# A change to a kernel

A Trainium2 kernel in raw Bass. Each change is traced through the code before it is run; then its result is given, and at the end why.

## The inputs

The reference program's inputs, by name, type and shape:

~~~text
x: float32 [16, 1024, 128]
adj: int32 [16, 1024, 1024]
L0_gnn_kernel_1: float32 [128, 256]
L0_gnn_bias_1: float32 [256]
L0_gnn_gamma_1: float32 [256]
L0_gnn_beta_1: float32 [256]
L0_gnn_kernel_2: float32 [256, 128]
L0_gnn_bias_2: float32 [128]
L0_gnn_gamma_2: float32 [128]
L0_gnn_beta_2: float32 [128]
L1_gnn_W: float32 [128, 128]
L1_gnn_a: float32 [256]
L2_gnn_a_0: float32 [128, 1]
L2_gnn_a_1: float32 [128, 1]
L2_gnn_a_2: float32 [128, 1]
L2_gnn_a_3: float32 [128, 1]
L3_gnn_W: float32 [128, 128]
L3_gnn_a: float32 [256, 1]
~~~

## The kernel

This version passes the check below. Parts that the changes do not touch are left out, as marked.

~~~python
import numpy as np
import concourse.bass as bass
from concourse import mybir
from contextlib import ExitStack
def gnn_stack_kernel(nc, x_in, adj, k1, b1, g1, be1, k2, b2, g2, be2,
                     w_l1, a_l1, a2_0, a2_1, a2_2, a2_3, w_l3, a_l3, out):
    fp32, i32 = mybir.dt.float32, mybir.dt.int32
    fp16, bf16, u8 = mybir.dt.float16, mybir.dt.bfloat16, mybir.dt.uint8
    ALU = mybir.AluOpType
    ACT = mybir.ActivationFunctionType
    AXX = mybir.AxisListType.X
    P = 128
# ... lines 13 to 28 left out
    with ctx:
# ... lines 30 to 526 left out
        with ExitStack() as c_ctx:
# ... lines 528 to 580 left out
                S["C", n] = csem(f"C_{n}")
# ... lines 582 to 589 left out
            P_SLOTS = [half(4).rearrange("p a b -> p (a b)"), half(6).rearrange("p a b -> p (a b)")]
# ... lines 591 to 647 left out
            with nc.Block() as block:
                @block.sync
                def _(sp):
# ... lines 651 to 659 left out
                    def run(i, hasC, hasB, hasA, next_q):
# ... lines 661 to 673 left out
                        if hasC:
# ... lines 675 to 699 left out
                def _(pool):
# ... lines 701 to 703 left out
                    def run(i, hasC, hasB, hasA):
# ... lines 705 to 712 left out
                    with pool.Fori(2, B) as i:
                        run(i, True, True, True)
                    run(B, True, True, False)
                @block.vector
                def _(dve):
                    def norm(x, b, src):
                        dve.drain()
                        for t in range(T):
                            nc.vector.bn_stats(st_c[x][:, t, :], src[:, t, :])
                        dve.drain()
                        for t in range(T):
                            nc.vector.bn_aggr(mv_c[x][:, t, :], st_c[x][:, t, :])
                        dve.drain()
                        nc.vector.tensor_scalar(rs_c[x][:, :], mv_c[x][:, :, 1], LN_EPS, None, ALU.add).then_inc(S[x, "var"], 1)
                    def shift(x, b):
                        dve.wait_ge(S[x, "rstd"], b + 1)
                        nc.vector.scalar_tensor_tensor(sf_c[x][:, :], mv_c[x][:, :, 0], -1.0, rs_c[x][:, :], ALU.mult,
                                                       ALU.mult).then_inc(S[x, "shift"], 1)
                    def highest(x, b, slot):
                        dve.wait_ge(S[x, "t_made"], b + 1)
                        nc.vector.reduce_max(top[:, :], P_SLOTS[slot], AXX).then_inc(S[x, "top"], 1)
                    def exponents(x, b, slot):
                        dve.wait_ge(S[x, "cols_made"], b + 1)
                        nc.vector.tensor_copy(cols[:, :, :].rearrange("p t k -> p (t k)"), P_SLOTS[slot][:, 0:2 * T]).then_inc(S[x, "cols"], 1)
                        dve.drain()
                        nc.vector.tensor_scalar(steep_t[x][:, :], cols[:, :, 0], STEEP, None, ALU.mult)
                        nc.vector.tensor_scalar(te[:, :], cols[:, :, 0], top[:, 0:1], None, ALU.subtract)
                        nc.vector.tensor_scalar(us[:, :], cols[:, :, 1], top[:, 0:1], 1.0 - SLOPE, ALU.add, ALU.mult)
                        dve.drain()
                        nc.vector.tensor_scalar(arg[:, 0, :], te[:, :], LOG_X, None, ALU.add)
                        nc.vector.tensor_scalar(arg[:, 1, :], te[:, :], SLOPE, LOG_X, ALU.mult, ALU.add)
                        nc.vector.tensor_scalar(arg[:, 2, :], us[:, :], 0.0, None, ALU.min)
                        nc.vector.tensor_scalar(arg[:, 3, :], us[:, :], -1.0, 0.0, ALU.mult, ALU.min).then_inc(S[x, "args"], 1)
                    def factors(x, b, slot):
                        dve.wait_ge(S[x, "exp"], b + 1)
                        dve.wait_ge(S[x, "wh_made"], b + 1)
                        wh = slot.rearrange("p (t d) -> p t d", t=T)
                        for k in range(2):
                            e = ex[x][:, k, :].unsqueeze(2)
                            nc.vector.tensor_copy(prod[:, k, :, P:PW], e)
                            last = nc.vector.tensor_tensor(prod[:, k, :, 0:P], wh, e.to_broadcast([P, T, P]), ALU.mult)
                            last.then_inc(S[x, "prod"], 1)
                    def low(x, b, k):
                        dve.wait_ge(S[x, "hi"], 2 * b + k + 1)
                        nc.vector.tensor_tensor(fac[x][:, k, :, PW:XW], prod[:, k, :, :], fac[x][:, k, :, 0:PW],
                                                ALU.subtract).then_inc(S[x, "fac"], 1)
                    def make_pos(x, b, j):
                        dve.wait_ge(S[x, "ring"][j % MR], (b * (T // MR) + j // MR + 1) * 16)
                        dve.wait_ge(S[x, "ind"], b * T + j + 1)
                        nc.vector.tensor_tensor(masks[x][:, 0, j, :], masks[x][:, 0, j, :], ring[x][:, j % MR, :],
                                                ALU.min).then_inc(S[x, "pos"], 1)
                    def make_neg(x, b, j):
                        dve.wait_ge(S[x, "pos"], b * T + j + 1)
                        nc.vector.tensor_tensor(masks[x][:, 1, j, :], ring[x][:, j % MR, :], masks[x][:, 0, j, :],
                                                ALU.subtract).then_inc(S[x, "mask"], 1)
                    def gather(x, b, c, q):
                        dve.wait_ge(S[x, "up"], b * T + c + 1)
                        nc.vector.scalar_tensor_tensor(agg[:, c, :], Q_SLOTS[q][:, 1, 0:XW], ex[x][:, 3, c:c + 1], up_part[:, c % 2, :],
                                                       ALU.mult, ALU.add).then_inc(S[x, "agg"], 1)
                    def quotients():
                        dve.drain()
                        nc.vector.tensor_tensor(quo[:, :, :], agg[:, :, 0:PW], agg[:, :, PW:XW], ALU.add)
                        dve.drain()
                        nc.vector.tensor_scalar(rec[:, :].unsqueeze(2), quo[:, :, P:PW], TINY, None, ALU.max)
                        dve.drain()
                        nc.vector.reciprocal(rec[:, :], rec[:, :])
                        dve.drain()
                    def off_tile(b, j):
                        dve.wait_ge(S["B", "ring"][j % 4], (b * (T // 4) + j // 4 + 1) * 16)
                        nc.vector.tensor_scalar(off[:, j % 4, :], off[:, j % 4, :], 1.0, 0.0, ALU.subtract, ALU.min).then_inc(S["B", "off"], 1)
                    def weights(b, j):
                        dve.wait_ge(S["B", "exps"], b * T + j + 1)
                        nc.vector.scalar_tensor_tensor(wts[:, j, :], lk[:, j % 2, :], 1.0, wts[:, j, :], ALU.max,
                                                       ALU.mult).then_inc(S["B", "wts"], 1)
                    def run(i, hasC, hasB, hasA):
                        if hasA:
                            dve.drain()
                            dve.wait_ge(S["A", "q_in"], i * 16 + 16)
                            nc.vector.tensor_scalar(qT[:, :], qT[:, :], sc_2[:, 0:1], sh_2[:, 0:1], ALU.mult, ALU.add).then_inc(S["A", "q"], 1)
                        if hasB:
# ... lines 793 to 802 stand in the diff
                            nc.vector.tensor_tensor(xA[:, :, :], xA[:, :, :], P_SLOTS[1].rearrange("p (t d) -> p t d", t=T),
                                                    ALU.add).then_inc(S["A", "x1"], 1)
                            norm("A", i, xA)
                        if hasC:
                            gather("C", i - 2, 2, 0)
                        if hasB:
                            for j in range(4):
                                off_tile(i - 1, j)
                        if hasC:
                            gather("C", i - 2, 3, 1)
                        if hasA:
# ... lines 814 to 834 stand in the diff
                        if hasB:
                            weights(i - 1, 0)
                        if hasC:
                            for c in range(T):
                                nc.vector.tensor_scalar(quo[:, c, 0:P], quo[:, c, 0:P], rec[:, c:c + 1], None, ALU.mult)
                            dve.drain()
                            nc.vector.tensor_scalar(agg[:, :, 0:P], quo[:, :, 0:P], 0.0, None, ALU.min).then_inc(S["C", "neg"], 1)
                        if hasB:
                            weights(i - 1, 1)
                            off_tile(i - 1, 4)
                        if hasA:
                            factors("A", i, Q_FLAT)
                        if hasB:
                            weights(i - 1, 2)
                            off_tile(i - 1, 5)
                        if hasC:
                            nc.vector.scalar_tensor_tensor(xC[:, :, :], quo[:, :, 0:P], 0.0, xC[:, :, :], ALU.max, ALU.add)
                            dve.drain()
                            dve.wait_ge(S["C", "neg_exp"], i - 1)
                            nc.vector.scalar_tensor_tensor(xC[:, :, :], agg[:, :, P:2 * P], -1.0, xC[:, :, :], ALU.add,
                                                           ALU.add).then_inc(S["C", "done"], 1)
                        if hasB:
                            weights(i - 1, 3)
                            off_tile(i - 1, 6)
                        if hasA:
                            low("A", i, 0)
                            low("A", i, 1)
                        if hasB:
                            weights(i - 1, 4)
                            off_tile(i - 1, 7)
                        if hasA:
                            make_pos("A", i, 0)
                        if hasB:
                            weights(i - 1, 5)
                        if hasA:
                            make_pos("A", i, 1)
                            make_neg("A", i, 0)
                        if hasB:
                            weights(i - 1, 6)
                        if hasA:
                            make_pos("A", i, 2)
                            make_neg("A", i, 1)
                        if hasB:
                            weights(i - 1, 7)
                        if hasB and (not isinstance(i, int) or i > 1):
                            dve.wait_ge(S["C", "out"], (i - 1) * 16)
                        for c in range(T):
                            if hasA and c + 2 < T:
                                if c + 3 < T:
                                    make_pos("A", i, c + 3)
                                make_neg("A", i, c + 2)
                            if hasB:
                                dve.wait_ge(S["B", "tile"], (i - 1) * T + c + 1)
                                nc.vector.tensor_scalar(recB[:, c:c + 1], Q_SLOTS[c % 2][:, 0, P:PW], TINY, None, ALU.max)
                                dve.drain()
                                nc.vector.reciprocal(recB[:, c:c + 1], recB[:, c:c + 1])
                                dve.drain()
                                last = nc.vector.scalar_tensor_tensor(xC[:, c, :], Q_SLOTS[c % 2][:, 0, 0:P], recB[:, c:c + 1], xB[:, c, :],
                                                                      ALU.mult, ALU.add)
                                last.then_inc(S["B", "done"], 1)
                        if hasB:
                            nc.vector.tensor_tensor(rec_top[:, 1, :], rec_top[:, 1, :], recB[:, :], ALU.max)
                        if hasB:
                            norm("C", i - 1, xC)
                        if hasA:
                            gather("A", i, 0, 0)
                        if hasB:
                            shift("C", i - 1)
# ... lines 903 to 918 stand in the diff
                            for c in range(1, T):
                                if c + 1 < T:
                                    make_pos("C", i - 1, c + 1)
                                make_neg("C", i - 1, c)
                        if hasA:
                            quotients()
                            nc.vector.tensor_tensor(rec_top[:, 0, :], rec_top[:, 0, :], rec[:, :], ALU.max)
                            for c in range(T):
                                last = nc.vector.scalar_tensor_tensor(xB[:, c, :], quo[:, c, 0:P], rec[:, c:c + 1], xA[:, c, :],
                                                                      ALU.mult, ALU.add)
                            last.then_inc(S["A", "done"], 1)
                    run(0, False, False, True)
                    run(1, False, True, True)
                    with dve.Fori(2, B) as i:
                        run(i, True, True, True)
                    run(B, True, True, False)
                    run(B + 1, True, False, False)
                @block.scalar
                def _(act):
                    def up(x, b, c, q, before):
                        act.wait_ge(S[x, "tile"], b * T + c + 1)
                        if c >= 2:
                            act.wait_ge(S[x, "agg"], b * T + c - 1)
                        elif before:
                            act.wait_ge(S[before[0], "agg"], (before[1] + 1) * T + c - 1)
                        nc.scalar.mul(up_part[:, c % 2, :], Q_SLOTS[q][:, 0, 0:XW], ex[x][:, 2, c:c + 1]).then_inc(S[x, "up"], 1)
                    def normed(x, b, src, dst, func):
                        act.wait_ge(S[x, "shift"], b + 1)
                        for t in range(T):
                            last = nc.scalar.activation(dst[:, t, 0:P], src[:, t, :], func, bias=sf_c[x][:, t:t + 1],
                                                        scale=rs_c[x][:, t:t + 1])
                        last.then_inc(S[x, "h"], 1)
                    def relu_hT(x, b, slot):
                        act.wait_ge(S[x, "hT_made"], b + 1)
                        nc.scalar.activation(hT[:, :], P_SLOTS[slot], ACT.Relu).then_inc(S[x, "hT"], 1)
                    def keep_s(x, b, slot):
                        act.wait_ge(S[x, "s_made"], b + 1)
                        if not (isinstance(b, int) and b == 0):
                            act.wait_ge(S[x, "ind"], b * T)
                        nc.scalar.copy(s_row[x][:, :], P_SLOTS[slot]).then_inc(S[x, "s_row"], 1)
                    def indicate(x, b, j):
                        if j == 0 and not (isinstance(b, int) and b == 0):
                            act.wait_ge(S[x, "tile"], b * T)
                        if j == 0:
                            act.wait_ge(S[x, "s_row"], b + 1)
                            if x == "C":
                                act.wait_ge(S["B", "tile"], (b + 1) * T)
                        nc.scalar.activation(masks[x][:, 0, j, :], s_row[x][:, :], ACT.Relu, bias=steep_t[x][:, j:j + 1],
                                             scale=STEEP).then_inc(S[x, "ind"], 1)
                    def exps(x, b):
                        act.wait_ge(S[x, "args"], b + 1)
                        nc.scalar.activation(ex[x][:, :, :], arg[:, :, :], ACT.Exp).then_inc(S[x, "exp"], 1)
                    def high(x, b, k):
                        act.wait_ge(S[x, "prod"], 2 * b + k + 1)
                        nc.scalar.copy(fac[x][:, k, :, 0:PW], prod[:, k, :, :]).then_inc(S[x, "hi"], 1)
                    def score_exps(b, j):
                        act.wait_ge(S["B", "gram"], b * T + j + 1)
                        if j >= 2 or not (isinstance(b, int) and b == 0):
                            act.wait_ge(S["B", "wts"], b * T + j - 1)
                        nc.scalar.activation(lk[:, j % 2, :], P_SLOTS[j % 2], ACT.Exp, scale=1.0 - SLOPE)
                        nc.scalar.activation(wts[:, j, :], P_SLOTS[j % 2], ACT.Exp, bias=shiftB[:, 0:1],
                                             scale=SLOPE).then_inc(S["B", "exps"], 1)
                    def run(i, hasC, hasB, hasA):
                        for c in range(T):
                            if hasC:
                                up("C", i - 2, c, c % 2, ("A", i - 1) if hasB and hasA or not isinstance(i, int) or i == B else ("C", i - 3))
                            if c == 0 and hasB:
# ... lines 986 to 992 stand in the diff
                                nc.scalar.copy(g_hi[:, :], hTB[:, :]).then_inc(S["B", "hi"], 1)
# ... lines 994 to 1002 stand in the diff
                        if hasB:
                            score_exps(i - 1, 0)
                        if hasB:
                            score_exps(i - 1, 1)
                        if hasC:
                            act.wait_ge(S["C", "neg"], i - 1)
                            nc.scalar.activation(agg[:, :, P:2 * P], agg[:, :, 0:P], ACT.Exp).then_inc(S["C", "neg_exp"], 1)
                        if hasB:
                            score_exps(i - 1, 2)
                        if hasA:
                            high("A", i, 0)
                        if hasB:
                            score_exps(i - 1, 3)
                        if hasA:
                            high("A", i, 1)
                        if hasB:
                            score_exps(i - 1, 4)
                        if hasA:
                            indicate("A", i, 0)
                        if hasB:
                            score_exps(i - 1, 5)
                        if hasA:
                            indicate("A", i, 1)
                        if hasB:
                            score_exps(i - 1, 6)
                        if hasA:
                            indicate("A", i, 2)
                        if hasB:
                            score_exps(i - 1, 7)
                        if hasA:
                            for j in range(3, T):
                                indicate("A", i, j)
                        for c in range(T):
                            if hasA:
# ... lines 1037 to 1054 stand in the diff
                    run(0, False, False, True)
                    run(1, False, True, True)
                    with act.Fori(2, B) as i:
                        run(i, True, True, True)
                    run(B, True, True, False)
                    run(B + 1, True, False, False)
                @block.tensor
                def _(pe):
                    free_p, free_q = [None, None], [None, None]
                    def take(free, slot, used, count):
                        if free[slot]:
                            pe.wait_ge(*free[slot])
                        free[slot] = (used, count)
                    def attend(x, b, c, q):
                        take(free_q, q, S[x, "agg"], b * T + c + 1)
                        if c == 0:
                            pe.wait_ge(S[x, "fac"], 2 * b + 2)
                        for k in range(2):
                            for j in range(T):
                                if c == 0 and k == 0:
                                    pe.wait_ge(S[x, "mask"], b * T + j + 1)
                                last = nc.tensor.matmul(Q_SLOTS[q][:, k, 0:XW], masks[x][:, k, j, c * P:c * P + P],
                                                        fac[x][:, k, j, :], start=(j == 0), stop=(j == T - 1))
                        last.then_inc(S[x, "tile"], 1)
                    def turn_h(x, b, src, slot, used):
                        take(free_p, slot, S[x, used], b + 1)
                        pe.wait_ge(S[x, "h"], b + 1)
                        for t in range(T):
                            last = nc.tensor.transpose(P_SLOTS[slot][:, t * P:t * P + P], src[:, t, 0:P], ident[:, :])
                        last.then_inc(S[x, "hT_made"], 1)
                    def project(x, b):
                        l = 0 if x == "A" else 1
                        take(free_p, 0, S[x, "s_row"], b + 1)
                        pe.wait_ge(S[x, "hT"], b + 1)
                        for c in range(CH):
                            last = nc.tensor.matmul(P_SLOTS[0][:, c * HALF:(c + 1) * HALF], v_rep[:, 2 * l, :],
                                                    hT[:, c * HALF:(c + 1) * HALF], start=True, stop=True)
                        last.then_inc(S[x, "s_made"], 1)
                        take(free_p, 1, S[x, "top"], b + 1)
                        for c in range(CH):
                            last = nc.tensor.matmul(P_SLOTS[1][:, c * HALF:(c + 1) * HALF], v_rep[:, 2 * l + 1, :],
                                                    hT[:, c * HALF:(c + 1) * HALF], start=True, stop=True)
                        last.then_inc(S[x, "t_made"], 1)
                    def columns(x, b):
                        l = 0 if x == "A" else 1
                        take(free_p, 0, S[x, "cols"], b + 1)
                        for t in range(T):
                            last = nc.tensor.matmul(P_SLOTS[0][:, 2 * t:2 * t + 2], hT[:, t * P:t * P + P], v2[:, l, :],
                                                    start=True, stop=True)
                        last.then_inc(S[x, "cols_made"], 1)
                    def values(x, b):
                        if x == "A":
                            take(free_q, 0, S[x, "prod"], 2 * b + 2)
                        else:
                            take(free_p, 1, S[x, "prod"], 2 * b + 2)
                        slot = Q_FLAT if x == "A" else P_SLOTS[1]
                        for t in range(T):
                            last = nc.tensor.matmul(slot[:, t * P:t * P + P], hT[:, t * P:t * P + P], w_use[:, cases.index(x), :],
                                                    start=True, stop=True)
                        last.then_inc(S[x, "wh_made"], 1)
                    def gram(b, j):
                        take(free_p, j % 2, S["B", "exps"], b * T + j + 1)
                        if j == 0:
                            pe.wait_ge(S["B", "lo"], b + 1)
                        pe.wait_ge(S["B", "off"], b * T + j + 1)
                        for c in range(CH):
                            cs = slice(c * HALF, (c + 1) * HALF)
                            js = slice(j * P, j * P + P)
                            nc.tensor.matmul(P_SLOTS[j % 2][:, cs], ag_hi[:, js], g_hi[:, cs], start=True, stop=False)
                            nc.tensor.matmul(P_SLOTS[j % 2][:, cs], ag_hi[:, js], g_lo[:, cs], start=False, stop=False)
                            nc.tensor.matmul(P_SLOTS[j % 2][:, cs], ag_lo[:, js], g_hi[:, cs], start=False, stop=False)
                            last = nc.tensor.matmul(P_SLOTS[j % 2][:, cs], pen_id[:, :], off[:, j % 4, cs], start=False, stop=True)
                        last.then_inc(S["B", "gram"], 1)
                    def weigh(b, c, q):
                        take(free_q, q, S["B", "done"], b * T + c + 1)
                        for j in range(T):
                            if c == 0:
                                pe.wait_ge(S["B", "wts"], b * T + j + 1)
                            last = nc.tensor.matmul(Q_SLOTS[q][:, 0, 0:PW], wts[:, j, c * P:c * P + P], hV[:, j, :],
                                                    start=(j == 0), stop=(j == T - 1))
                        last.then_inc(S["B", "tile"], 1)
                    def run(i, hasC, hasB, hasA):
                        for c in range(T):
                            if hasC:
                                attend("C", i - 2, c, c % 2)
                            if c == 1 and hasA:
                                take(free_p, 1, S["A", "x1"], i + 1)
                                pe.wait_ge(S["A", "q"], i + 1)
# ... lines 1143 to 1155 stand in the diff
                        if hasA:
                            values("A", i)
                        if hasB:
                            for j in range(1, T):
                                gram(i - 1, j)
                            for c in range(T):
                                weigh(i - 1, c, c % 2)
# ... lines 1163 to 1175 stand in the diff
                        free_p[1] = (S["C", "prod"], 2 * i)
                        free_q[0] = (S["A", "agg"], (i + 1) * T - 1)
                        free_q[1] = (S["A", "agg"], (i + 1) * T)
                    run(0, False, False, True)
                    run(1, False, True, True)
                    with pe.Fori(2, B) as i:
                        after(i - 1)
                        run(i, True, True, True)
                    after(B - 1)
                    run(B, True, True, False)
                    run(B + 1, True, False, False)
        retire_sems()
        limit = sb("limit", [P, 6])
        fine = sb("fine", [P, 1])
        apart = sb("apart", [P, NT])
        redo = sb("redo", [1, 1], i32)
        f_fine, f_sum, f_redo = sem("f_fine"), sem("f_sum"), sem("f_redo")
        REC_MAX = 64.0
        REC_B_MAX = 1e36
        with nc.Block() as block:
            @block.vector
            def _(dve):
                nc.vector.tensor_tensor(apart[:, :], sq_all[:, :], deg_all[:, :], ALU.subtract)
                dve.drain()
                nc.vector.tensor_reduce(limit[:, 0:1], apart[:, :], AXX, ALU.max, apply_absolute_value=True)
                nc.vector.reduce_max(limit[:, 1:2], r_top[:, :], AXX)
                nc.vector.reduce_max(limit[:, 2:3], rec_top[:, 0, :], AXX)
                nc.vector.reduce_max(limit[:, 3:4], rec_top[:, 2, :], AXX)
                nc.vector.reduce_max(limit[:, 4:5], rec_top[:, 1, :], AXX)
                nc.vector.reduce_max(limit[:, 5:6], spread[:, :], AXX)
                dve.drain()
                nc.vector.tensor_scalar(fine[:, :], limit[:, 0:1], 0.25, None, ALU.is_le)
                for value, most in ((limit[:, 1:2], ROW_MAX), (limit[:, 2:3], REC_MAX), (limit[:, 3:4], REC_MAX),
                                    (limit[:, 4:5], REC_B_MAX), (limit[:, 5:6], 1000.0), (bound_B[:, :], B_MAX),
                                    (norm_W[:, :], W_MAX)):
                    dve.drain()
                    last = nc.vector.scalar_tensor_tensor(fine[:, :], value, most, fine[:, :], ALU.is_le, ALU.mult)
                last.then_inc(f_fine, 1)
                dve.wait_ge(f_sum, 1)
                nc.vector.tensor_scalar(redo[0:1, 0:1], ps[0:1, 0, 0:1], P - 0.5, None, ALU.is_lt).then_inc(f_redo, 1)
            @block.tensor
            def _(pe):
                pe.wait_ge(f_fine, 1)
                nc.tensor.matmul(ps[0:1, 0, 0:1], fine[:, :], ones[:, 0:1], start=True, stop=True).then_inc(f_sum, 1)
        any_ctx = ctx.enter_context(ExitStack())
        def asb(name, shape, dt=fp32):
            return sb("any_" + name, shape, dt, any_ctx)
        def asem(name):
            return sem("any_" + name)
        xg, hg, cen = asb("xg", [P, T, P]), asb("hg", [P, T, P]), asb("cen", [P, T, P])
        lstat, lmv, lrs = asb("lstat", [P, T, 6]), asb("lmv", [P, T, 2]), asb("lrs", [P, T])
        adj_i = asb("adj_i", [P, N], i32)
        val, msk, sco, pro, tmp = (asb(n, [P, N]) for n in ("val", "msk", "sco", "pro", "tmp"))
        proT = asb("proT", [P, T, P])
        whT = asb("whT", [P, P])
        yT = asb("yT", [P, O2, P])
        yn = asb("yn", [P, O2, P])
        stats1 = asb("stats1", [P, O2, B * T, 6])
        stats2 = asb("stats2", [P, B * CH, 6])
        mv1, rs1 = asb("mv1", [P, O2, 2]), asb("rs1", [P, O2])
        sc1, sh1 = asb("sc1", [P, O2]), asb("sh1", [P, O2])
        mv2, rs2, sc2, sh2 = asb("mv2", [P, 1, 2]), asb("rs2", [P, 1]), asb("sc2", [P, 1]), asb("sh2", [P, 1])
        w_all = asb("w_all", [P, T, N])
        RK = asb("RK", [P, T, P])
        pT = asb("pT", [P, N])
        hT, Vn, Tb = asb("hT", [P, N]), asb("Vn", [P, T, P]), asb("Tb", [P, N])
        Sc = asb("Sc", [P, T])
        nmax, rsum, rinv, rok = asb("nmax", [P, 1]), asb("rsum", [P, 1]), asb("rinv", [P, 1]), asb("rok", [P, 1])
        si = asb("si", [P, 1])
        ah = asb("ah", [P, 4, P])
        neg_o, exp_o, pos_o = asb("neg_o", [P, P]), asb("exp_o", [P, P]), asb("pos_o", [P, P])
        x_loaded, var_ready, rstd_ready, h_ready = (asem(n) for n in ("x_loaded", "var_ready", "rstd_ready", "h_ready"))
        adj_loaded, adj_real, adjT_made = (asem(n) for n in ("adj_loaded", "adj_real", "adjT_made"))
        logits_ready, exp_ready, w_ready, w_saved = (asem(n) for n in ("logits_ready", "exp_ready", "w_ready", "w_saved"))
        wT_made, wT_ready, whT_made, whT_ready = (asem(n) for n in ("wT_made", "wT_ready", "whT_made", "whT_ready"))
        y_made, y_ready, y_saved = (asem(n) for n in ("y_made", "y_ready", "y_saved"))
        def any_norm_dve(dve, count):
            for t in range(T):
                nc.vector.bn_stats(lstat[:, t, :], xg[:, t, :])
            dve.drain()
# ... lines 1256 to 1671 left out
~~~

## The check

Each version is built for the chip and then run in the instruction-level simulator with its race detector on. The run must end, and the outputs must be finite and agree with the reference within bounds. A version can fail by a data race, a semaphore race, a deadlock, NaN or inf, wrong values, a read of memory that it has not written, or a refusal by the build. The simulator fills memory that was never written with NaN and refuses most reads of bytes that still belong to an earlier tile.

## Change 1, to the kernel above

~~~diff
--- before.py
+++ after.py
@@ -793,10 +793,9 @@
                             norm("B", i - 1, xB)
                         if hasC:
                             gather("C", i - 2, 0, 0)
+                            gather("C", i - 2, 1, 1)
                         if hasB:
                             shift("B", i - 1)
-                        if hasC:
-                            gather("C", i - 2, 1, 1)
                         if hasA:
                             dve.wait_ge(S["A", "x_in"], i * 16 + 16)
                             dve.wait_ge(S["A", "qT_made"], i + 1)
@@ -814,21 +813,20 @@
                             shift("A", i)
                         if hasC:
                             gather("C", i - 2, 4, 0)
+                            gather("C", i - 2, 5, 1)
                         if hasB:
                             dve.wait_ge(S["B", "hi"], i)
                             nc.vector.tensor_tensor(g_lo[:, :], hTB[:, :], g_hi[:, :], ALU.subtract)
                             dve.wait_ge(S["B", "ahi"], i)
                             nc.vector.tensor_tensor(ag_lo[:, :], ahB[:, :], ag_hi[:, :], ALU.subtract).then_inc(S["B", "lo"], 1)
                         if hasC:
-                            gather("C", i - 2, 5, 1)
+                            gather("C", i - 2, 6, 0)
                         if hasA:
                             highest("A", i, 1)
                         if hasC:
-                            gather("C", i - 2, 6, 0)
+                            gather("C", i - 2, 7, 1)
                         if hasA:
                             exponents("A", i, 0)
-                        if hasC:
-                            gather("C", i - 2, 7, 1)
                         if hasC:
                             quotients()
                             nc.vector.tensor_tensor(rec_top[:, 2, :], rec_top[:, 2, :], rec[:, :], ALU.max)
@@ -903,16 +901,14 @@
                         for c in range(1, T):
                             if hasA:
                                 gather("A", i, c, c % 2)
-                            if c == 2 and hasB:
+                            if c == 4 and hasB:
                                 highest("C", i - 1, 1)
-                            if c == 3 and hasB:
+                            if c == 5 and hasB:
                                 exponents("C", i - 1, 0)
-                            if c == 5 and hasB:
-                                factors("C", i - 1, P_SLOTS[1])
-                            if c == 6 and hasB:
-                                make_pos("C", i - 1, 0)
-                                low("C", i - 1, 0)
-                        if hasB:
+                        if hasB:
+                            factors("C", i - 1, P_SLOTS[1])
+                            make_pos("C", i - 1, 0)
+                            low("C", i - 1, 0)
                             make_pos("C", i - 1, 1)
                             low("C", i - 1, 1)
                             make_neg("C", i - 1, 0)
@@ -986,7 +982,7 @@
                                 normed("B", i - 1, xB, hV, ACT.Relu)
                             if c == 3 and hasA:
                                 normed("A", i, xA, hN, ACT.Identity)
-                            if c == 2 and hasB:
+                            if c == 3 and hasB:
                                 act.wait_ge(S["B", "hT_made"], i)
                                 nc.scalar.copy(hTB[:, :], P_SLOTS[0]).then_inc(S["B", "hT"], 1)
                                 act.wait_ge(S["B", "hT"], i)
@@ -994,9 +990,9 @@
                                 nc.scalar.mul(ahB[:, :], hTB[:, :], a2_use[:, 0:1]).then_inc(S["B", "ah"], 1)
                                 act.wait_ge(S["B", "ah"], i)
                                 nc.scalar.copy(ag_hi[:, :], ahB[:, :]).then_inc(S["B", "ahi"], 1)
-                            if c == 4 and hasA:
+                            if c == 5 and hasA:
                                 relu_hT("A", i, 1)
-                            if c == 5 and hasA:
+                            if c == 6 and hasA:
                                 keep_s("A", i, 0)
                         if hasA:
                             exps("A", i)
@@ -1037,18 +1033,16 @@
                                 up("A", i, c, c % 2, ("C", i - 2) if hasC else ("A", i - 1) if hasB else None)
                             if c == 0 and hasB:
                                 normed("C", i - 1, xC, hN, ACT.Identity)
-                            if c == 1 and hasB:
+                            if c == 2 and hasB:
                                 relu_hT("C", i - 1, 1)
-                            if c == 2 and hasB:
+                            if c == 3 and hasB:
                                 keep_s("C", i - 1, 0)
-                            if c == 4 and hasB:
+                            if c == 5 and hasB:
                                 exps("C", i - 1)
-                            if c == 5 and hasB:
-                                indicate("C", i - 1, 0)
-                            if c == 6 and hasB:
-                                high("C", i - 1, 0)
-                                indicate("C", i - 1, 1)
-                        if hasB:
+                        if hasB:
+                            indicate("C", i - 1, 0)
+                            high("C", i - 1, 0)
+                            indicate("C", i - 1, 1)
                             high("C", i - 1, 1)
                             for j in range(2, T):
                                 indicate("C", i - 1, j)
@@ -1143,13 +1137,13 @@
                                 for t in range(T):
                                     last = nc.tensor.transpose(P_SLOTS[1][:, t * P:t * P + P], qT[:, t * P:t * P + P], ident[:, :])
                                 last.then_inc(S["A", "qT_made"], 1)
-                            if c == 2 and hasB:
+                            if c == 3 and hasB:
                                 turn_h("B", i - 1, hV, 0, "hT")
-                            if c == 4 and hasA:
+                            if c == 5 and hasA:
                                 turn_h("A", i, hN, 1, "hT")
-                            if c == 5 and hasA:
+                            if c == 6 and hasA:
                                 project("A", i)
-                            if c == 6 and hasA:
+                            if c == 7 and hasA:
                                 columns("A", i)
                         if hasB:
                             gram(i - 1, 0)
@@ -1163,13 +1157,13 @@
                         for c in range(T):
                             if hasA:
                                 attend("A", i, c, c % 2)
-                            if c == 1 and hasB:
+                            if c == 2 and hasB:
                                 turn_h("C", i - 1, hN, 1, "hT")
-                            if c == 2 and hasB:
+                            if c == 3 and hasB:
                                 project("C", i - 1)
-                            if c == 3 and hasB:
+                            if c == 4 and hasB:
                                 columns("C", i - 1)
-                            if c == 4 and hasB:
+                            if c == 5 and hasB:
                                 values("C", i - 1)
                     def after(i):
                         free_p[0] = (S["C", "cols"], i)
~~~

### Trace

1. The diff in order.
 - DVE, first half: `gather("C", i - 2, 1, 1)` moves from after `shift("B", i - 1)` to before it (S[C,"up"], S[C,"agg"], S[B,"shift"], Q slot 1, `up_part`).
 - DVE: gathers 5, 6 and 7 of C each move one place earlier, around the `g_lo`/`ag_lo` block, `highest("A")` and `exponents("A")`.
 - DVE, second half: `highest("C")` goes from c=2 to 4, `exponents("C")` from 3 to 5, and `factors`, `make_pos` 0 and `low` 0 go after the loop.
 - ACT, first half: the `hTB` block goes from c=2 to 3, `relu_hT("A")` from 4 to 5, `keep_s("A")` from 5 to 6.
 - ACT, second half: `relu_hT("C")` 1 to 2, `keep_s` 2 to 3, `exps` 4 to 5, `indicate` 0, `high` 0 and `indicate` 1 after the loop.
 - PE, first half: `turn_h("B")` 2 to 3, `turn_h("A")` 4 to 5, `project` 5 to 6, `columns` 6 to 7.
 - PE, second half: `turn_h("C")`, `project`, `columns` and `values` each one c later.
 No shape, buffer or semaphore is new.

2. Trip i=0 (hasA only). PE issues the `qT` transposes at c=1, `turn_h("A")` at 5, `project` at 6, `columns` at 7. ACT issues `normed("A")` at 3, `relu_hT` at 5, `keep_s` at 6, then `exps`. DVE issues the x1 add, `norm("A")`, `shift`, `highest`, `exponents`. `turn_h` needs "h", `project` needs "hT", `columns` needs "s_row" through `take(free_p, 0, ...)`, and `exps` needs "args" from `exponents`. Each producer stands earlier on its own queue than anything that depends on its consumer. The trip gets through.

3. Trip i=1 (B and A), first half. DVE: `norm("B")`, `shift("B", 0)`, x1, `norm("A")`, off tiles, `shift("A")`, then waits "hi" and "ahi". No C gathers exist here. ACT: `normed("B", 0)` at c=0 waits shift ≥ 1, which DVE gives. At c=3 `normed("A", 1)` comes before the `hTB` block; it waits S[A,"shift"] ≥ 2, which DVE gives before it waits on "hi". PE does `turn_h("B")` at c=3 into slot 0 and `turn_h("A")` at 5 into slot 1 after x1. This closes.

4. Second half, trip 1. Can `highest("C")` at c=4 starve PE? PE has `project` at c=3, whose second part takes slot 1 after "hT", given by ACT's `relu_hT` at c=2. `values` at c=5 takes slot 1 on "top". PE's `attend` 5 before it needs `agg` through gather 3 only, so DVE reaches gather 4 and `highest`. Closed by `take(free_p, 1, S[x, "prod"], 2 * b + 2)`, which waits on the earlier "top".

5. Does `exps("C")` at ACT c=5 block gather 5? `up("A", i, 5)` is issued before it in the same trip of the loop. DVE then runs gather 5 and `exponents`, which gives "args". ACT goes on to `up` 6. Closed. `normed("C")` at c=0 waits for `shift("C")`, and DVE puts `shift("C")` after `gather("A", i, 0, 0)` and before gather 1, so that order works: `up` 0 stands ahead of `normed`.

6. After the loop: DVE `factors`, `make_pos` 0, `low` 0, `make_pos` 1, `low` 1; ACT `indicate` 0, `high` 0, `indicate` 1, `high` 1. `high` 0 needs prod from `factors`, `make_pos` 0 needs ind 1, `low` 0 needs hi 1. The orders match. The ring loads that `make_pos` awaits are in lines left out, on queues the diff does not alter; nothing printed ties them to this move.

7. First hunk with hasC and hasB, at i=2. DVE: `norm("B", 1, xB)`, `gather("C", 0, 0, 0)`, `gather("C", 0, 1, 1)`, then `shift("B", 1)`. Gather 0 waits `S["C","up"]` ≥ 1. ACT starts with `up("C", 0, 0, 0, ...)`, which gives 1 after PE's tile 1. Gather 0 completes.

8. Where is up = 2 made? Gather 1 has `dve.wait_ge(S[x, "up"], b * T + c + 1)`, that is 0·8+1+1 = 2. Only `up` increments this semaphore, on ACT at c=1. Between c=0 and c=1 ACT meets `if c == 0 and hasB:` and `normed("B", i - 1, xB, hV, ACT.Relu)`, a line the diff leaves in place.

9. `normed` opens with `act.wait_ge(S[x, "shift"], b + 1)`: S[B,"shift"] ≥ 2 at b=1. Its increments come only from `shift` on DVE, once per B step. Trip 1 gave 1. The second is the `then_inc(S[x, "shift"], 1)` of `shift("B", 1)`, which now stands behind gather 1 on the DVE queue.

10. Could ACT or DVE pass over the wait? The Trainium skill gives the ACT and DVE queues as strict FIFO, and each engine runs its own in-order instruction stream. So ACT stays at shift ≥ 2 with the value 1, never reaching `up` 1; DVE stays at up ≥ 2 with the value 1, never reaching `shift`. The cycle is: gather 1 → up 1 → `normed("B")` → `shift("B")` → gather 1.

11. Does another engine help? PE can finish tiles 1 and 2, since `attend` 1 needs only the earlier slot release, but that feeds only `tile`. The rstd producer feeds `S["B","rstd"]`, which DVE has not yet come to wait on. In the old order `shift("B")` stood between gathers 0 and 1, which is the order ACT needs, as in step 5. With B = 16 the loop body has the cycle at i=2.

12. Remaining moves, briefly. ACT c=3: `up` 3 needs agg ≥ 2, then `normed("A")` needs `shift("A")`, which DVE puts after gather 3; gather 3 needs `up` 3, already issued. Gather 5 before the `g_lo` block needs `up` 5, after ACT's c=3 `hTB` block; ACT's `relu_hT("A")` at c=5 comes after `up` 5. Gather 6 before `highest("A")` needs `up` 6, behind `relu_hT` at c=5, which needs PE's `turn_h("A")` at c=5. That `attend` 5 needs agg 4, which DVE has given. Gather 7 before `exponents("A")` needs `up` 7, behind `keep_s` at c=6, which needs `project` at c=6; PE's `attend` 7 needs agg 6. These close.

13. Weighing: one fault, certain on every schedule, met at the first trip that has both C and B. Before it, trips 0 and 1 order cleanly in the printed lines. The forecast is that DVE and ACT wait on each other at i=2, so the run never ends.

Verdict before the run: it deadlocks (chance of passing: 2 in 100).

### Result

The version deadlocked.

~~~text
DeadlockException: Deadlock detected!
simulate(): machine quiescent with 49 timeline(s) still parked — deadlock:
  core 0 I-2864: parked on SemWait { wait: SyncWait { sync_type: semaphore, id: 108, ant_name: Some("A_var"), wait_mode: sem_ge_reg, wait_value: None, wait_reg: Some("Pool_tmp_2861") }, receive_overhead_ns: 35 }
  core 0 I-3356: parked on SemWait { wait: SyncWait { sync_type: semaphore, id: 159, ant_name: Some("C_up"), wait_mode: sem_ge_reg, wait_value: None, wait_reg: Some("DVE_tmp_3353") }, receive_overhead_ns: 7 }
  core 0 I-4229: parked on SemWait { wait: SyncWait { sync_type: semaphore, id: 176, ant_name: Some("B_shift"), wait_mode: sem_ge_reg, wait_value: None, wait_reg: Some("Activation_Activation___fori_4210_i_snap_4213") }, receive_overhead_ns: 8 }
[cut]
~~~

## Trying a fix

Steps 7 to 10 found this fault: I-3356 is DVE parked on C_up inside gather 1, and I-4229 is ACT parked on B_shift inside `normed("B", ...)`. I-2864, Pool on A_var, waits for the `norm("A", i, xA)` behind gather 1. The list is cut after these three.

~~~diff
--- before.py
+++ after.py
@@ -794,7 +794,8 @@
                         if hasC:
                             gather("C", i - 2, 0, 0)
+                        if hasB:
+                            shift("B", i - 1)
+                        if hasC:
                             gather("C", i - 2, 1, 1)
-                        if hasB:
-                            shift("B", i - 1)
                         if hasA:
                             dve.wait_ge(S["A", "x_in"], i * 16 + 16)
~~~

With `shift("B", i - 1)` ahead of gather 1, ACT finishes `normed("B", ...)`, issues `up` 1 and releases DVE. The patch restores an order that passed and adds no wait or count. The other moves stay: recounted over both halves, each `up` stands on ACT before the wait that needs its gather. The remaining risk is the left-out lines of sync and Pool, where ring loads might depend on the later C steps; that weighs little. Chance of passing: 90 in 100.

The patched version passed the check.

The run confirms that the C_up and B_shift cycle is gone and that no further fault shows in the simulator; the patched version was not run on a chip. The patch cures the fault. It takes back the first DVE hunk, so gathers 0 and 1 of C no longer stand side by side; every other move stays, though no run tested one alone. That Pool's wait is for the `norm` behind gather 1 is only likely, since Pool's trip body is left out.

## Why change 1 failed

The deciding rule is in the code: a wait may not stand ahead, on its own engine, of an increment that the engine feeding the wait must itself wait for before it can feed it. It binds because the ACT and DVE streams are in order; the Trainium skill calls those queues strict FIFO. Before the change, `shift("B", i - 1)` stood between the two gathers, which matched ACT's order. A chip would hang too (not run).

The trace in hindsight. The forecast was right, and by the real cause; steps 7 to 10 decided it. The message confirms the DVE and ACT ends. The pass of the patched version settles, for the simulator, the closures of steps 2 to 6 and 12, including step 6, which rested on ring loads in left-out lines. The trace named no second fault, and none appeared.

To carry over. When a wait is moved ahead of an increment on one engine, list every wait that the engine feeding it must itself pass first on its own queue, in each kind of trip, and see that none of them needs the increment now behind the moved wait, directly or through another engine.
